# A change to a kernel

A Trainium2 kernel in raw Bass. Each change is traced through the code before it is run; then its result is given, and at the end why.

## The inputs

The reference program's inputs, by name, type and shape:

~~~text
x: float32 [4, 512, 512]
ctx_1024: float32 [4, 512, 256]
L0_attn_w_atten: float32 [1536, 512]
L0_attn_w_proj: float32 [512, 512]
L0_xattn_Wq: float32 [128, 256]
L0_xattn_bq: float32 [128]
L0_xattn_Wk: float32 [128, 256]
L0_xattn_bk: float32 [128]
L0_ffn_W_router: float32 [512, 8]
L0_ffn_We_gate: float32 [8, 512, 352]
L0_ffn_We_up: float32 [8, 512, 352]
L0_ffn_We_down: float32 [8, 352, 512]
L0_ffn_Ws_gate: float32 [512, 704]
L0_ffn_Ws_up: float32 [512, 704]
L0_ffn_Ws_down: float32 [704, 512]
~~~

## The kernel

This version passes the check below. Parts that the changes do not touch are left out, as marked.

~~~python
from contextlib import ExitStack
import numpy as np
import concourse.bass as bass
from concourse import mybir
P = 128
F32 = mybir.dt.float32
F32R = mybir.dt.float32r
I32 = mybir.dt.int32
ALU = mybir.AluOpType
ACT = mybir.ActivationFunctionType
AX_X = mybir.AxisListType.X
BATCHES, TOKENS, DIM = 4, 512, 512
CTX = 256
HEADS, HDIM = 16, 32
EXPERTS, EDIM = 8, 352
SHARED = 2
SLOTS = EXPERTS + SHARED
TT = TOKENS // P
TILES = BATCHES * TT
CC = DIM // P
GROUPS = HEADS * HDIM // P
GH = P // HDIM
STEPS = GROUPS * TT
BT = 256
BA = BT // P
BLOCKS = BATCHES * TOKENS // BT
ROUTED_BLOCKS = 2 * BLOCKS + EXPERTS - 1
SLOT_COLS = (ROUTED_BLOCKS + 1) * BA
GU_SIZE, D_SIZE = SLOTS * 2 * DIM * EDIM, SLOTS * EDIM * DIM
EXP_LAG, DIVIDE_LAG, TURN_LAG, WEIGH_LAG = 1, 2, 3, 4
HCHUNKS = [(f * P, min(P, EDIM - f * P)) for f in range((EDIM + P - 1) // P)]
NF = len(HCHUNKS)
EPS = 1e-5
SCALE = float(HDIM) ** -0.5
MASKED = -1e30
LOWEST = -3e38
def build(nc, x, ctxT, waT, wpT, wqT, wkT, bq, bk, wr, we, cosT, sinT, out):
    with ExitStack() as stack:
        def sb(name, shape, dt=F32):
            return stack.enter_context(nc.sbuf_tensor(name, shape, dt))
        def sem(name):
            return stack.enter_context(nc.semaphore(name))
        acc = sb("acc", [P, TILES, DIM])
        ident = sb("ident", [P, P])
        onehot = sb("onehot", [P, 2, TILES, EXPERTS])
        weight = sb("weight", [P, 2, TILES])
        slot_i = sb("slot_i", [P, 2, TILES], I32)
        first_i = sb("first_i", [P, EXPERTS + 1], I32)
        xn3_d = nc.dram_tensor("xn3_d", [BATCHES * TOKENS, DIM], F32).ap()
        token_d = nc.dram_tensor("token_d", [SLOT_COLS * P, 1], I32).ap()
        y_d = nc.dram_tensor("y_d", [(ROUTED_BLOCKS + 1) * BT, DIM], F32).ap()
        attention = stack.enter_context(ExitStack())
        def sb(name, shape, dt=F32):
            return attention.enter_context(nc.sbuf_tensor(name, shape, dt))
# ... lines 55 to 85 left out
        xn = sb("xn", [P, TT, DIM])
        yT = sb("yT", [P, GROUPS, TOKENS])
        q2 = sb("q2", [P, TOKENS])
        k2 = sb("k2", [P, TOKENS])
# ... lines 90 to 101 left out
        def sb(name, shape, dt=F32):
            return stack.enter_context(nc.sbuf_tensor(name, shape, dt))
# ... lines 104 to 126 left out
                self.sg_done = sem(name + "_sg_done")
                self.h_done = sem(name + "_h_done")
                self.h_hi_done = sem(name + "_h_hi_done")
                self.hT_done = sem(name + "_hT_done")
                self.y_mm = sem(name + "_y_mm")
                self.y_out = sem(name + "_y_out")
        shared = Path("shared")
        picked = sb("picked", [P, 2, 2, DIM])
        pick_i = sb("pick_i", [P, 2, 2], I32)
        tri = sb("tri", [P, P])
        ones = sb("ones", [P, P])
        zero_row = sb("zero_row", [P, DIM])
        tok_i = sb("tok_i", [P, TILES], I32)
        table_zero = sb("table_zero", [P, SLOT_COLS], I32)
        table = sb("table", [P, SLOT_COLS], I32)
        table_cur = sb("table_cur", [P, BA], I32)
        both = sb("both", [P, TILES, EXPERTS])
        tots = sb("tots", [P, TILES, EXPERTS])
        before = sb("before", [P, TILES + 1, EXPERTS])
        steps = sb("steps", [P, EXPERTS, BLOCKS - 1])
        more = sb("more", [P, EXPERTS, BLOCKS - 1])
        nblk = sb("nblk", [P, EXPERTS])
        first = sb("first", [P, EXPERTS + 1])
        first_row = sb("first_row", [P, EXPERTS])
        row = sb("row", [P, TILES, EXPERTS])
        row_k = sb("row_k", [P, 2, TILES])
        place_lo = sb("place_lo", [P, 2, TILES], I32)
        place_hi = sb("place_hi", [P, 2, TILES], I32)
        place_i = sb("place_i", [P, 2, TILES], I32)
        routed = Path("routed")
        shared.loads, routed.loads = 1, BA
        ps = stack.enter_context(nc.psum_tensor("ps", [P, 8, 512], F32))
        S_BANK, T_BANK, O_BANK, QK_BANK, X_BANK = 0, 2, 4, 5, 6
        PROJ_BANKS = (S_BANK, S_BANK + 1, X_BANK, X_BANK + 1)
        NEXT_BANK = QK_BANK
        V_BANKS = (O_BANK, T_BANK, T_BANK + 1, O_BANK)
        XT_BANK, Y_BANK, COUNT_BANK = 3, 5, 7
        VALUES = {3 * t + at: (t, chunks) for t in range(TT) for at, chunks in enumerate(((0, 1), (2,), (3,)))}
        VALUE_COPIES = {3 * t + 3: t for t in range(TT)}
        QK_PLACES = {0: (0, (0, 1)), 1: (0, (2, 3)), 3: (1, (0, 1)), 4: (1, (2, 3))}
        ROPE_PLACES = {2: (0, (0,)), 4: (0, (1,)), 5: (1, (0,)), 7: (1, (1,))}
        CTX_QK = {1: 0, 2: 1}
        LN2_TURNS = {4: (0,), 5: (1,), 7: (2,), 8: (3,)}
        ENERGIES = {10: (0,), 11: (1,), 20: (2,), 21: (3,)}
        E_MAX, E_EXP, E_DIVIDE, E_TURN, E_COPY = 1, 2, 4, 5, 7
        MIXES = {28 + TT * t + c: (t, c) for t in range(TT) for c in range(TT)}
        MIX_ADDS = {28 + TT * t + TT: (t,) for t in range(TT)}
        LN2_SCALES = {0: 0, 1: 1, 2: 2, 3: 3}
        LN3_STATS = {33: 0, 37: 1, 41: 2, 45: 3}
        LN3_VARIANCE = 46
        LN3_SCALES = {48: 0, 49: 1, 50: 2, 51: 3}
        LN3_TURNS = {50: (0,), 51: (1,), 53: (2,), 54: (3,)}
        ROUTES = {56 + t: t for t in range(TT)}
        ROUTE, END_ROUTE = 64, 60
        CROSS_PLACES = END_ROUTE + 2
        NEXT_STATS = {22: (0, 1), 23: (2, 3)}
        NEXT_VARIANCE = 24
        NEXT_SCALES = {26: 0, 27: 1, 29: 2, 30: 3}
        NEXT_TURNS = {40: 0, 42: 1, 44: 2, 46: 3}
        NEXT_QK = 48
        PROJECTIONS = {64 + (GROUPS - 1) * t + g: (t, g) for t in range(TT) for g in range(GROUPS - 1)}
        SPLIT_PLACES = (56, 60, 64, 68, 72, 76)
        EARLY_BLOCKS, EARLY_PERIOD = 5, 7
        EARLY_GU = {1: 0, 2: 1, 3: 2}
        EARLY_TURN = 4
        EARLY_Y = {7: 0, 8: 1}
        EARLY_PLACES = (EARLY_BLOCKS - 1) * EARLY_PERIOD + 10
        COUNT_PLACE = CROSS_PLACES // 2
        def early(place, steps):
            for j in range(EARLY_BLOCKS):
                if place - j * EARLY_PERIOD in steps:
                    yield j, steps[place - j * EARLY_PERIOD]
        def later(steps, by):
            return {place + by: value for place, value in steps.items()}
        def second_ln(b):
            return b * 3 - 1
        def next_ln(b):
            return 1 if isinstance(b, int) and b == 0 else b * 3
        def third_ln(b, last):
            return b * 3 if last else b * 3 + 1
        def route_place(p):
            return END_ROUTE if isinstance(p, int) and p == BATCHES - 1 else ROUTE
        END_LN = 3 * BATCHES - 2
        def queries_keys(place, b, last, table):
            group, at = divmod(place, STEPS)
            if at in table and group + 1 < GROUPS:
                yield (b, group + 1) + table[at]
            if place - NEXT_QK in table and not last:
                yield (b + 1, 0) + table[place - NEXT_QK]
        x_loaded = sem("x_loaded")
        wa_loaded = sem("wa_loaded")
        tables_loaded = sem("tables_loaded")
        w_loaded = sem("w_loaded")
        ctx_loaded = sem("ctx_loaded")
        consts = sem("consts")
        zeroed = sem("zeroed")
        ln_stats = sem("ln_stats")
        ln_var = sem("ln_var")
        ln_rstd = sem("ln_rstd")
        ln_xn = sem("ln_xn")
        ln_tr = sem("ln_tr")
        ln_xnT = sem("ln_xnT")
        v_mm = sem("v_mm")
        v_done = sem("v_done")
        qk_mm = sem("qk_mm")
        qk_used = sem("qk_used")
# ... lines 233 to 271 left out
        count_mm = sem("count_mm")
        d_link = sem("d_link")
        slots_ready = sem("slots_ready")
        table_cleared = sem("table_cleared")
# ... lines 276 to 286 left out
        def pass_wait(eng):
            eng.nop().then_inc(waited, 1)
        W_LOADS = 7
        STACK = 2 * 3 * GH * 16
        ROUTER_LINKS = 19
        ROPE_LINKS = 4
        def weight_chunks(gu, d):
            return ([gu[:, i:i + 2, :] for i in range(0, 2 * CC, 2)] +
                    [d[:, 0:NF - 1, :], d[0:HCHUNKS[-1][1], NF - 1, :]])
        WC = CC + 2
        RAW = 3 * 16
        def block_range(eng, e):
            lo = eng.value_load(first_i[0:1, bass.ds(e, 1)], min_val=0, max_val=ROUTED_BLOCKS - 1)
            hi = eng.value_load(first_i[0:1, bass.ds(e + 1, 1)], min_val=1, max_val=ROUTED_BLOCKS)
            return lo, hi
# ... lines 302 to 305 left out
        NCTX = CTX // P
        block = stack.enter_context(nc.Block())
        @block.sync
        def _(sp):
            sp.dma_start(acc[:, 0:TT, :], x_v[0]).then_inc(x_loaded, 16)
            def load_context(p):
                sp.wait_ge(aT_done, p * TT)
                sp.dma_start(ctx_sb[:], ctx_v[:, bass.ds(p * NCTX, NCTX), :]).then_inc(ctx_loaded, 16)
            def stack_heads(b, g):
                for i, (stacks, parts) in enumerate(((qs, (rope_b, rope_b, rope_a)), (ks, (rope_b, rope_a, rope_b)))):
                    sp.wait_ge(rope_done, b * (2 * GROUPS) + (2 * g + i + 1))
                    for j, part in enumerate(parts):
                        for h in range(GH):
                            sp.dma_start(stacks[j * HDIM:(j + 1) * HDIM, g % 2, h, :].bitcast(F32),
                                         part[i][h * HDIM:(h + 1) * HDIM, :]).then_inc(stacked, 16)
            def store_xn3(p, ln):
                sp.wait_ge(ln_xn, ln * TT + TT)
                sp.dma_start(xn3_v[:, bass.ds(p * TT, TT), :], xn[:]).then_inc(xn3_stored, 16)
            loads = [(wa_loaded, [(wa_sb[:], waT.rearrange("(c p) n -> p c n", p=P))]),
                     (tables_loaded, [(cos_sb[:], cosT), (sin_sb[:], sinT)]),
                     (w_loaded, [(wp_sb[:], wpT.rearrange("(c p) n -> p c n", p=P)),
# ... lines 327 to 329 left out
                                 (bias_sb[:, 0:1], bq), (bias_sb[:, 1:2], bk),
                                 (acc[:, TT:TILES, :], x[TT * P:, :].rearrange("(t p) d -> p t d", p=P))])]
            for loaded, moves in loads:
                if loaded is w_loaded:
                    stack_heads(0, 0)
                for dst, src in moves:
                    sp.dma_start(dst, src).then_inc(loaded, 16)
            gu_v = we[0:GU_SIZE].rearrange("(r p n) -> p r n", p=P, n=EDIM)
            d_v = we[GU_SIZE:GU_SIZE + D_SIZE].rearrange("(r n) -> r n", n=DIM)
            def load_weights(s):
                if not isinstance(s, int) or s:
                    sp.wait_ge(lo_made, s * WC)
                f0, fn = HCHUNKS[-1]
                sp.dma_start(gu_raw[:], gu_v[:, bass.ds(s * (2 * CC), 2 * CC), :]).then_inc(raw_loaded, 16)
                sp.dma_start(d_raw[:, 0:NF - 1, :], d_v[bass.ds(s * EDIM, (NF - 1) * P), :]
                             .rearrange("(f p) n -> p f n", p=P)).then_inc(raw_loaded, 16)
                sp.dma_start(d_raw[0:fn, NF - 1, :], d_v[bass.ds(s * EDIM + f0, fn), :]).then_inc(raw_loaded, 16)
            def beside(b, p, last=False):
                if p is not None:
                    load_context(p)
                for g in range(1, GROUPS):
                    stack_heads(b, g)
                if last:
                    load_weights(0)
                if p is not None:
                    store_xn3(p, third_ln(b, last))
                if not last:
                    stack_heads(b + 1, 0)
# ... lines 358 to 361 left out
            def load_tokens(block):
                sp.dma_start(shared.x[:], xn3_v[:, bass.ds(block * BA, BA), :]).then_inc(shared.x_loaded, 16)
            load_context(BATCHES - 1)
            sp.wait_ge(yT_done, BATCHES * GROUPS)
            load_tokens(0)
            load_weights(1)
# ... lines 368 to 379 left out
            def store_blocks(e):
                lo, hi = block_range(sp, e)
                with sp.Fori(lo, hi) as j:
                    sp.wait_ge(routed.y_out, j * BA + (BA + 2))
                    sp.dma_start(y_d[bass.ds(j * BT, BT), :].rearrange("(a p) d -> p a d", p=P), y_sb[:])\
                        .then_inc(y_stored, 16)
# ... lines 386 to 393 left out
            def store_out(j):
                sp.wait_ge(tile_done, j + 1)
                sp.dma_start(out_v[:, bass.ds(j * BA, BA), :], acc[:, bass.ds(j * BA, BA), :]).then_inc(stored, 16)
# ... lines 397 to 405 left out
        def _(pool):
# ... lines 407 to 417 left out
            def root(ln):
                pool.wait_ge(ln_var, ln + 1)
                nc.gpsimd.tensor_tensor(rstd[:], veps[:], power[:], ALU.pow).then_inc(ln_rstd, 1)
            def rotate(b, g):
                for i in range(2):
                    e = b * (2 * GROUPS) + (2 * g + i)
                    low, high = rope_a[i], rope_b[i]
                    pool.wait_ge(rope_link, e * ROPE_LINKS + 1)
                    nc.gpsimd.tensor_tensor(low[:], low[:], sin_sb[:], ALU.mult).then_inc(rope_sine, 1)
                    pool.wait_ge(rope_link, e * ROPE_LINKS + 4)
                    nc.gpsimd.tensor_tensor(low[:].bitcast(F32R), low[:], high[:], ALU.subtract).then_inc(rope_done, 1)
            def beside(b, last=False):
                if not isinstance(b, int) or b:
                    root(second_ln(b))
                rotate(b, 1)
                rotate(b, 2)
                if not last:
                    root(next_ln(b))
                rotate(b, 3)
                if not isinstance(b, int) or b:
                    root(third_ln(b, last))
                if not last:
                    rotate(b + 1, 0)
# ... lines 441 to 454 left out
            nc.gpsimd.memset(zero_row[:], 0.0).then_inc(consts_b, 1)
            nc.gpsimd.iota(tok_i[:], pattern=[[P, TILES]], base=0, channel_multiplier=1).then_inc(consts_b, 1)
            nc.gpsimd.iota(steps[:], pattern=[[0, EXPERTS], [BT, BLOCKS - 1]], base=BT, channel_multiplier=0,
                           allow_small_or_imprecise_dtypes=True).then_inc(consts_b, 1)
# ... lines 459 to 463 left out
            for k in range(2):
                for t in range(TILES):
                    pool.indirect_dma_start(out=token_d, out_offset=bass.IndirectOffsetOnAxis(
                        ap=place_i[:, k, t:t + 1], axis=0), in_=tok_i[:, t:t + 1], in_offset=None)\
                        .then_inc(table_written, 16)
            pool.wait_ge(table_written, 16 * 2 * TILES)
            pool.dma_start(table[:], token_d.rearrange("(p n) o -> p (n o)", p=P)).then_inc(table_loaded, 16)
            pool.wait_ge(table_loaded, 16)
            def gather(block):
                nc.gpsimd.tensor_copy(table_cur[:], table[:, bass.ds(block * BA, BA)]).then_inc(cur_copied, 1)
                pool.wait_ge(cur_copied, block + 1)
                pass_wait(pool)
                for a in range(BA):
                    pool.indirect_dma_start(out=routed.x[:, a, :], out_offset=None, in_=xn3_d,
                                            in_offset=bass.IndirectOffsetOnAxis(ap=table_cur[:, a:a + 1], axis=0))\
                        .then_inc(routed.x_loaded, 16)
# ... lines 480 to 502 left out
        def _(act):
            def copy_turned(dst, ln, tiles, banks=(X_BANK, X_BANK + 1)):
                for t in tiles:
                    act.wait_ge(ln_tr, ln * TT + t + 1)
                    nc.scalar.copy(dst[:, :, t * P:(t + 1) * P],
                                   ps[:, banks[t % 2], :].rearrange("p (c n) -> p c n", c=CC)).then_inc(ln_xnT, 1)
            def exponentials(b, n, h):
                w = (n % TT + 1) * P
                if h == 0:
                    act.wait_ge(nb_done, b * STEPS + n + 1)
                pr = probs[n % TT][:, h, 0:w]
                nc.scalar.activation(pr, pr, ACT.Exp, bias=nb[:, n % 2, h:h + 1], scale=SCALE,
                                     accum_out=sums[:, n % 2, h:h + 1]).then_inc(exp_done, 1)
            def copy_probsT(b, n, h):
                w = (n % TT + 1) * P
                if n >= 2 and h == 0:
                    act.wait_ge(pv_mm, b * STEPS + n - 1)
                act.wait_ge(pT_mm, b * HEADS * TT + GH * n + h + 1)
                nc.scalar.copy(probsT[n % 2][:, h, 0:w], ps[:, T_BANK + h % 2, 0:w]).then_inc(pT_done, 1)
            def copy_yT(b, n):
                if n % TT == TT - 1:
                    act.wait_ge(pv_mm, b * STEPS + n + 1)
                    nc.scalar.copy(yT[:, n // TT, :], ps[:, O_BANK, :]).then_inc(yT_done, 1)
            def cross(p, ln2, ln3, place):
# ... lines 527 to 536 left out
                for t in ENERGIES.get(place - E_COPY, ()):
                    act.wait_ge(aT_mm, p * TT + t + 1)
                    nc.scalar.copy(attT[:, :, t * P:(t + 1) * P],
                                   ps[:, X_BANK + t % 2, :].rearrange("p (c n) -> p c n", c=TT)).then_inc(aT_done, 1)
                copy_turned(xn_xT, ln3, LN3_TURNS.get(place - 1, ()))
                if place == route_place(p):
                    act.wait_ge(r_shift, p + 1)
                    nc.scalar.activation(r_sc[:], r_t[:], ACT.Exp).then_inc(r_exp, 1)
            def high_part(n, buf, i):
                src, dst = weight_chunks(gu_raw, d_raw)[i], weight_chunks(gu_hi[buf], d_hi[buf])[i]
                nc.scalar.copy(dst, src).then_inc(hi_made, 1)
            def copy_values(b, place):
                if place in VALUE_COPIES:
                    t = VALUE_COPIES[place]
                    act.wait_ge(v_mm, b * TT + t + 1)
                    nc.scalar.copy(v_sb[:, t, :], ps[:, V_BANKS[t], :]).then_inc(v_done, 1)
            def attend(b, p, last=False):
# ... lines 554 to 556 left out
                for r in range(STEPS + WEIGH_LAG):
                    for h in range(GH):
# ... lines 559 to 567 left out
                        if place - 1 in NEXT_TURNS and not last:
                            act.wait_ge(qk_mm, b * (2 * GROUPS) + 2 * GROUPS)
                            copy_turned(xnT, next_ln(b), (NEXT_TURNS[place - 1],), (NEXT_BANK, NEXT_BANK))
                        if place in SPLIT_PLACES and last:
                            if place == SPLIT_PLACES[0]:
                                act.wait_ge(raw_loaded, RAW)
                                act.wait_ge(stacked, BATCHES * GROUPS * STACK)
                            high_part(0, 0, SPLIT_PLACES.index(place))
                    if 0 <= r - WEIGH_LAG < STEPS:
# ... lines 577 to 583 left out
            def split(n, buf):
                act.wait_ge(slot_done, n - 1)
                act.wait_ge(raw_loaded, n * RAW + RAW)
                for i in range(WC):
                    high_part(n, buf, i)
            def turn(path, block):
                for a in range(BA):
                    act.wait_ge(path.x_turned, block * BA + a + 1)
                    nc.scalar.copy(path.xT_hi[:, :, a * P:(a + 1) * P],
                                   ps[:, XT_BANK + a, :].rearrange("p (c n) -> p c n", c=CC)).then_inc(path.xT_hi_done, 1)
            def silu_chunk(path, j, f):
                fn = HCHUNKS[f][1]
                act.wait_ge(path.gu_mm, j * NF + f + 1)
                nc.scalar.activation(sg[0:fn, f, :], ps[0:fn, f, 0:BT], ACT.Silu).then_inc(path.sg_done, 1)
            def hidden_high(path, j, f):
                fn = HCHUNKS[f][1]
                act.wait_ge(path.h_done, j * NF + NF + f + 1)
                nc.scalar.copy(h_hi[0:fn, f, :], hf[0:fn, f, :]).then_inc(path.h_hi_done, 1)
            def silu(path, j):
                for f in range(NF + 1):
                    if f < NF:
                        silu_chunk(path, j, f)
                    if f >= 1:
                        hidden_high(path, j, f - 1)
                turn(path, j + 1)
# ... lines 609 to 636 left out
        def _(pe):
            pe.wait_ge(consts, 3)
            def turn_tile(ln, t, src, bank):
                for c in range(CC):
                    last = nc.tensor.transpose(ps[:, bank, c * P:(c + 1) * P], src[:, t, c * P:(c + 1) * P], ident[:])
                last.then_inc(ln_tr, 1)
            def turn_ln(ln, tiles, src, free):
                for t in tiles:
                    pe.wait_ge(ln_xn, ln * TT + t + 1)
                    if t < 2:
                        pe.wait_ge(free[t][0], free[t][1])
                    else:
                        pe.wait_ge(ln_xnT, ln * TT + t - 1)
                    turn_tile(ln, t, src, X_BANK + t % 2)
            def turn_next(b, t):
                ln = next_ln(b)
                pe.wait_ge(ln_xn, ln * TT + t + 1)
                if t == 0:
                    pe.wait_ge(qk_used, b * (2 * GROUPS) + 2 * GROUPS)
                else:
                    pe.wait_ge(ln_xnT, ln * TT + t)
                turn_tile(ln, t, xn1, NEXT_BANK)
            def project_qk(b, g, i, chunks):
                e = 2 * g + i
                if chunks[0] == 0 and (not isinstance(b, int) or b or e):
                    pe.wait_ge(qk_used, b * (2 * GROUPS) + e)
                for c in chunks:
                    col = i * DIM + g * P
                    last = nc.tensor.matmul(ps[:, QK_BANK, :], wa_sb[:, c, col:col + P], xnT[:, c, :],
                                            start=(c == 0), stop=(c == CC - 1))
                if CC - 1 in chunks:
                    last.then_inc(qk_mm, 1)
            def scores(b, n, h):
                g, i = divmod(n, TT)
                w = max((i + 1) * P, 2 * P)
                if h == 0:
                    pe.wait_ge(stacked, b * (GROUPS * STACK) + (g + 1) * STACK)
                if n or h >= 2:
                    pe.wait_ge(s_masked, b * HEADS * TT + GH * n + h - 1)
                nc.tensor.matmul(ps[:, S_BANK + h % 2, 0:w], qs[:, g % 2, h, i * P:(i + 1) * P],
                                 ks[:, g % 2, h, 0:w],
                                 start=True, stop=True).then_inc(s_mm, 1)
            def turn_probs(b, n, h):
                pe.wait_ge(p_ready, b * HEADS * TT + GH * n + h + 1)
                if n or h >= 2:
                    pe.wait_ge(pT_done, b * HEADS * TT + GH * n + h - 1)
                for j in range(n % TT + 1):
                    last = nc.tensor.transpose(ps[:, T_BANK + h % 2, j * P:(j + 1) * P],
                                               probs[n % TT][:, h, j * P:(j + 1) * P], ident[:])
                last.then_inc(pT_mm, 1)
            def weigh(b, n, j):
                g, i = divmod(n, TT)
                if j == 0:
                    pe.wait_ge(pT_done, b * HEADS * TT + GH * n + GH)
                    if i == 0 and g >= 1:
                        pe.wait_ge(yT_done, b * GROUPS + g)
                for h in range(GH):
                    last = nc.tensor.matmul(ps[h * HDIM:(h + 1) * HDIM, O_BANK, i * P:(i + 1) * P],
# ... lines 695 to 699 left out
            def project_out(b, t, g):
                out_mm = nc.tensor.matmul(ps[:, PROJ_BANKS[t], :], yT[:, g, t * P:(t + 1) * P], wp_sb[:, g, :],
                                          start=(g == 0), stop=(g == GROUPS - 1))
                if g == GROUPS - 1:
                    out_mm.then_inc(proj_mm, 1)
            def project_last(p):
                pe.wait_ge(yT_done, p * GROUPS + GROUPS)
                for t in range(TT):
                    project_out(p, t, GROUPS - 1)
            def cross(p, ln2, ln3, place):
# ... lines 710 to 726 left out
                for t in ENERGIES.get(place - E_TURN, ()):
# ... lines 728 to 731 left out
                    last.then_inc(aT_mm, 1)
                if place in MIXES:
                    t, c = MIXES[place]
                    if c == 0 and t < 2:
                        pe.wait_ge(aT_done, p * TT + TT)
# ... lines 737 to 740 left out
                    if c == TT - 1:
                        mix.then_inc(xm_mm, 1)
                turn_ln(ln3, LN3_TURNS.get(place, ()), xn, [(xm_added, p * TT + TT - 1), (xm_added, p * TT + TT)])
                if place in ROUTES:
                    t = ROUTES[place]
                    pe.wait_ge(ln_xnT, ln3 * TT + TT)
                    for c in range(CC):
# ... lines 748 to 752 left out
            def values(b, place):
                if place in VALUES:
                    t, chunks = VALUES[place]
                    if place == 3 * (TT - 1):
                        pe.wait_ge(v_done, b * TT + 1)
                    for c in chunks:
                        v = nc.tensor.matmul(ps[:, V_BANKS[t], :], xnT[:, c, t * P:(t + 1) * P],
                                             wa_sb[:, c, 2 * DIM:3 * DIM], start=(c == 0), stop=(c == CC - 1))
                    if CC - 1 in chunks:
                        v.then_inc(v_mm, 1)
            def attend(b, p, last=False):
# ... lines 764 to 770 left out
                for r in range(STEPS + WEIGH_LAG):
# ... lines 772 to 777 left out
                    for h in range(GH):
# ... lines 779 to 785 left out
                        if p is not None:
                            values(b, place)
                        if place in PROJECTIONS:
                            t, g = PROJECTIONS[place]
                            if g == 0 and t == 0:
                                if p is None:
                                    pe.wait_ge(w_loaded, 16 * W_LOADS)
                                pe.wait_ge(s_masked, b * (HEADS * TT) + HEADS * TT)
                                pe.wait_ge(yT_done, b * GROUPS + (GROUPS - 1))
                            if g == 0 and t == 2 and p is not None:
                                pe.wait_ge(r_shift, p + 1)
# ... lines 797 to 817 left out
            def turn(path, block):
                pe.wait_ge(path.x_loaded, block * (16 * path.loads) + 16 * path.loads)
                for a in range(BA):
                    for c in range(CC):
                        last = nc.tensor.transpose(ps[:, XT_BANK + a, c * P:(c + 1) * P], path.x[:, a, c * P:(c + 1) * P],
                                                   ident[:])
                    last.then_inc(path.x_turned, 1)
            def gate_up(path, j, buf, f):
                f0, fn = HCHUNKS[f]
                pe.wait_ge(path.h_done, j * NF + f + 1)
                for m in range(2):
                    terms = [(w, xT, m * CC + c, c) for w, xT in ((gu_hi[buf], path.xT_hi), (gu_lo[buf], path.xT_hi),
                                                                  (gu_hi[buf], path.xT_lo)) for c in range(CC)]
                    for i, (w, xT, r, c) in enumerate(terms):
                        last = nc.tensor.matmul(ps[0:fn, f, m * BT:(m + 1) * BT], w[:, r, f0:f0 + fn], xT[:, c, :],
                                                start=(i == 0), stop=(i == len(terms) - 1))
                last.then_inc(path.gu_mm, 1)
            def down(buf, f, a, bank):
                fn = HCHUNKS[f][1]
                for i, (h, w) in enumerate(((h_hi, d_hi[buf]), (h_hi, d_lo[buf]), (h_lo, d_hi[buf]))):
                    last = nc.tensor.matmul(ps[:, bank, :], h[0:fn, f, a * P:(a + 1) * P], w[0:fn, f, :],
                                            start=(f == 0 and i == 0), stop=(f == NF - 1 and i == 2),
                                            skip_group_check=True)
                return last
            def expert(path, j, buf):
                pe.wait_ge(path.xT_done, j * BA + BA)
                for f in range(NF):
                    gate_up(path, j, buf, f)
                turn(path, j + 1)
                pe.wait_ge(path.y_out, j * BA + BA)
                for f in range(NF):
                    pe.wait_ge(path.hT_done, j * NF + f + 1)
                    for a in range(BA):
                        last = down(buf, f, a, Y_BANK + a)
                        if f == NF - 1:
                            last.then_inc(path.y_mm, 1)
            turn(shared, 0)
            for place in range(EARLY_PLACES):
                for half in range(2):
                    cross(BATCHES - 1, END_LN, END_LN + 1, 2 * place + half)
                if place == COUNT_PLACE:
                    pe.wait_ge(consts_b, 6)
                    pe.wait_ge(both_done, 1)
                    flat = both[:].rearrange("p t e -> p (t e)")
                    nc.tensor.matmul(ps[:, COUNT_BANK, 0:P], tri[:], flat, start=True, stop=True)
                    nc.tensor.matmul(ps[:, COUNT_BANK, P:2 * P], ones[:], flat, start=True, stop=True)\
                        .then_inc(count_mm, 1)
                for j, f in early(place, EARLY_GU):
# ... lines 866 to 898 left out
        def _(dve):
# ... lines 900 to 902 left out
            def tile_stats(b, ln, t):
                nc.vector.bn_stats(stats[:, t, :], acc[:, bass.ds(b * TT + t, 1), :]
                                   .rearrange("p o d -> p (o d)")).then_inc(ln_stats, 1)
            def variances(ln):
                per = 2 * TT
                dve.wait_ge(ln_stats, ln * per + TT)
                pass_wait(dve)
                for t in range(TT):
                    nc.vector.bn_aggr(mv[:, t, :], stats[:, t, :]).then_inc(ln_stats, 1)
                dve.wait_ge(ln_stats, ln * per + per)
                nc.vector.tensor_scalar(veps[:], mv[:, :, 1], EPS, None, ALU.add).then_inc(ln_var, 1)
            def scale(dst, b, ln, t):
                if t == 0:
                    if not isinstance(ln, int) or ln:
                        dve.wait_ge(ln_tr, ln * TT)
                    dve.wait_ge(ln_rstd, ln + 1)
                nc.vector.tensor_scalar(dst[:, t, :], acc[:, bass.ds(b * TT + t, 1), :]
                                        .rearrange("p o d -> p (o d)"), mv[:, t, 0:1], rstd[:, t:t + 1],
                                        ALU.subtract, ALU.mult).then_inc(ln_xn, 1)
            swap = [i ^ 1 for i in range(32)]
            def rope(b, g, i, steps):
                e = 2 * g + i
                links = b * (2 * GROUPS * ROPE_LINKS) + e * ROPE_LINKS
                raw, low, high = ps[:, QK_BANK, :], rope_a[i], rope_b[i]
                if 0 in steps:
                    if not isinstance(b, int) or b or g:
                        dve.wait_ge(stacked, b * (GROUPS * STACK) + g * STACK)
                    dve.wait_ge(qk_mm, b * (2 * GROUPS) + e + 1)
                    pass_wait(dve)
                    nc.vector.stream_shuffle(low[:], raw, swap).then_inc(rope_link, 1)
# ... lines 933 to 935 left out
                if 1 in steps:
                    dve.wait_ge(rope_sine, b * (2 * GROUPS) + (e + 1))
                    nc.vector.tensor_tensor(low[:], low[:], high[:], ALU.add).then_inc(rope_link, 1)
                    dve.wait_ge(rope_link, links + 3)
                    nc.vector.tensor_copy(high[:].bitcast(F32R), low[:]).then_inc(rope_link, 1)
            def mask_and_max(b, n, h):
# ... lines 942 to 947 left out
                nc.vector.tensor_tensor_reduce(probs[n % TT][:, h, 0:w], ps[:, S_BANK + h % 2, 0:w],
                                               mask[:, TOKENS - w:], 1.0, LOWEST, ALU.add, ALU.max,
                                               mx[:, n % 2, h:h + 1]).then_inc(s_masked, 1)
                if h == GH - 1:
                    dve.wait_ge(s_masked, b * HEADS * TT + GH * n + GH)
                    nc.vector.tensor_scalar(nb[:, n % 2, :], mx[:, n % 2, :], -SCALE, None, ALU.mult).then_inc(nb_done, 1)
            def divide(b, n, h):
                w = (n % TT + 1) * P
                if h == 0:
                    dve.wait_ge(exp_done, b * HEADS * TT + GH * n + GH)
                    nc.vector.reciprocal(rsum[:, n % 2, :], sums[:, n % 2, :]).then_inc(rsum_done, 1)
                    dve.wait_ge(rsum_done, b * STEPS + n + 1)
                pr = probs[n % TT][:, h, 0:w]
                nc.vector.tensor_scalar(pr, pr, rsum[:, n % 2, h:h + 1], None, ALU.mult).then_inc(p_ready, 1)
            def add_to_residual(b, t, bank, ready, added):
                dve.wait_ge(ready, b * TT + t + 1)
                tile = acc[:, bass.ds(b * TT + t, 1), :].rearrange("p o d -> p (o d)")
                nc.vector.tensor_tensor(tile, tile, ps[:, bank, :], ALU.add).then_inc(added, 1)
            def after_projection(p, ln):
                for t in range(TT):
                    add_to_residual(p, t, PROJ_BANKS[t], proj_mm, proj_added)
                    dve.wait_ge(proj_added, p * TT + t + 1)
                    pass_wait(dve)
                    tile_stats(p, ln, t)
                variances(ln)
            def route(b):
                count = [0]
                def link(ins):
                    count[0] += 1
                    ins.then_inc(r_link, 1)
                    dve.wait_ge(r_link, b * ROUTER_LINKS + count[0])
                def wide(m):
                    return m.unsqueeze(2).to_broadcast([P, TT, EXPERTS])
# ... lines 981 to 984 left out
                dve.wait_ge(r_exp, b + 1)
                link(nc.vector.tensor_reduce(r_m[:], r_sc[:], AX_X, ALU.add))
                link(nc.vector.reciprocal(r_m[:], r_m[:]))
                link(nc.vector.tensor_tensor(r_sc[:], r_sc[:], wide(r_m[:]), ALU.mult))
                def pick(k, values, scratch):
                    tiles = bass.ds(b * TT, TT)
                    link(nc.vector.tensor_reduce(r_m[:], values, AX_X, ALU.max))
                    link(nc.vector.tensor_copy(weight[:, k, tiles], r_m[:]))
                    link(nc.vector.tensor_tensor(scratch, values, wide(r_m[:]), ALU.is_lt))
                    link(nc.vector.scalar_tensor_tensor(out=scratch, in0=scratch, scalar=float(EXPERTS),
                                                        in1=iota8[:], op0=ALU.mult, op1=ALU.add))
                    link(nc.vector.tensor_reduce(r_m[:], scratch, AX_X, ALU.min))
                    link(nc.vector.tensor_tensor(r_oh[:], iota8[:], wide(r_m[:]), ALU.is_equal))
                    link(nc.vector.tensor_copy(onehot[:, k, tiles, :], r_oh[:]))
                pick(0, r_sc[:], r_t[:])
                link(nc.vector.scalar_tensor_tensor(out=r_t[:], in0=r_oh[:], scalar=-2.0, in1=r_sc[:],
                                                    op0=ALU.mult, op1=ALU.add))
                pick(1, r_t[:], r_t[:])
                assert count[0] == ROUTER_LINKS, count
            def cross(p, ln2, ln3, place):
                if place in LN2_SCALES:
# ... lines 1006 to 1015 left out
                for t in ENERGIES.get(place - E_DIVIDE, ()):
# ... lines 1017 to 1019 left out
                    nc.vector.tensor_scalar(att[:, t % 2, :], att[:, t % 2, :], a_rsum[:, t:t + 1], None,
                                            ALU.mult).then_inc(a_ready, 1)
                for t in MIX_ADDS.get(place, ()):
                    add_to_residual(p, t, X_BANK + t % 2, xm_mm, xm_added)
                if place in LN3_STATS:
                    dve.wait_ge(xm_added, p * TT + LN3_STATS[place] + 1)
                    pass_wait(dve)
                    tile_stats(p, ln3, LN3_STATS[place])
                if place == LN3_VARIANCE:
                    variances(ln3)
                if place in LN3_SCALES:
                    scale(xn, p, ln3, LN3_SCALES[place])
                if place == route_place(p):
                    route(p)
            def low_part(n, buf, i):
                dve.wait_ge(hi_made, n * WC + (i + 1))
                src, high, dst = (weight_chunks(gu, d)[i] for gu, d in
                                  ((gu_raw, d_raw), (gu_hi[buf], d_hi[buf]), (gu_lo[buf], d_lo[buf])))
                nc.vector.tensor_tensor(dst, src, high.bitcast(F32), ALU.subtract).then_inc(lo_made, 1)
            def attend(b, p, last=False):
                if p is not None:
# ... lines 1041 to 1051 left out
                            cross(p, second_ln(b), third_ln(b, last), place)
                        if not last:
                            for t in NEXT_STATS.get(place, ()):
                                if t == 0 and p is None:
                                    dve.wait_ge(w_loaded, 16 * W_LOADS)
                                    pass_wait(dve)
                                tile_stats(b + 1, next_ln(b), t)
                            if place == NEXT_VARIANCE:
                                variances(next_ln(b))
                            if place in NEXT_SCALES:
                                scale(xn1, b + 1, next_ln(b), NEXT_SCALES[place])
                        if place in SPLIT_PLACES and last:
                            low_part(0, 0, SPLIT_PLACES.index(place))
            for t in range(TT):
                tile_stats(0, 0, t)
            variances(0)
            for t in range(TT):
                scale(xn1, 0, 0, t)
            dve.wait_ge(tables_loaded, 32)
            for i in range(2):
                rope(0, 0, i, range(2))
            attend(0, None)
            with dve.Fori(1, BATCHES - 1) as b:
                attend(b, b - 1)
            attend(BATCHES - 1, BATCHES - 2, last=True)
            for k in range(2):
                dve.nop().then_inc(picked_used[k], 1)
            for path in (shared, routed):
                dve.nop().then_inc(path.h_done, NF)
                dve.nop().then_inc(path.y_out, BA)
            dve.nop().then_inc(y_stored, 16)
            after_projection(BATCHES - 1, END_LN)
            count = [0]
            def link(ins):
                count[0] += 1
                ins.then_inc(d_link, 1)
                dve.wait_ge(d_link, count[0])
            within = ps[:, COUNT_BANK, 0:P].rearrange("p (t e) -> p t e", e=EXPERTS)
            def count_tokens():
                dve.wait_ge(xn3_stored, 16 * BATCHES + 1)
                nc.vector.tensor_tensor(both[:], onehot[:, 0], onehot[:, 1], ALU.add).then_inc(both_done, 1)
                link(nc.vector.memset(before[:, 0, :], 0.0))
                link(nc.vector.memset(first[:, 0:1], 0.0))
                dve.wait_ge(count_mm, 1)
                dve.wait_ge(consts_b, 6)
                link(nc.vector.tensor_copy(tots[:], ps[:, COUNT_BANK, P:2 * P].rearrange("p (t e) -> p t e", e=EXPERTS)))
                for t in range(TILES):
                    link(nc.vector.tensor_tensor(before[:, t + 1, :], before[:, t, :], tots[:, t, :], ALU.add))
            def place_experts():
                link(nc.vector.tensor_tensor(more[:], before[:, TILES, :].unsqueeze(2)
                                             .to_broadcast([P, EXPERTS, BLOCKS - 1]), steps[:], ALU.is_gt))
                link(nc.vector.tensor_reduce(nblk[:], more[:], AX_X, ALU.add))
                link(nc.vector.tensor_scalar(nblk[:], nblk[:], 1.0, None, ALU.add))
                for e in range(EXPERTS):
                    link(nc.vector.tensor_tensor(first[:, e + 1:e + 2], first[:, e:e + 1], nblk[:, e:e + 1], ALU.add))
                link(nc.vector.tensor_copy(first_i[:], first[:]))
                link(nc.vector.tensor_scalar(first_row[:], first[:, 0:EXPERTS], float(BT), None, ALU.mult))
                link(nc.vector.tensor_tensor(row[:], within, before[:, 0:TILES, :], ALU.add))
                link(nc.vector.tensor_tensor(row[:], row[:], first_row[:].unsqueeze(1)
                                             .to_broadcast([P, TILES, EXPERTS]), ALU.add))
                for k in range(2):
                    link(nc.vector.tensor_tensor(both[:], onehot[:, k], row[:], ALU.mult))
                    link(nc.vector.tensor_reduce(row_k[:, k, :], both[:], AX_X, ALU.add))
                link(nc.vector.tensor_copy(slot_i[:], row_k[:]))
                link(nc.vector.tensor_scalar(place_lo[:], slot_i[:], P - 1, None, ALU.bitwise_and))
                link(nc.vector.tensor_scalar(place_hi[:], slot_i[:], P.bit_length() - 1, None,
                                             ALU.arith_shift_right))
                nc.vector.scalar_tensor_tensor(out=place_i[:], in0=place_lo[:], scalar=float(SLOT_COLS),
                                               in1=place_hi[:], op0=ALU.mult, op1=ALU.add).then_inc(slots_ready, 1)
            def turn(path, block):
                for a in range(BA):
                    dve.wait_ge(path.xT_hi_done, block * BA + a + 1)
                    cols = slice(a * P, (a + 1) * P)
                    nc.vector.tensor_tensor(path.xT_lo[:, :, cols], ps[:, XT_BANK + a, :].rearrange("p (c n) -> p c n", c=CC),
                                            path.xT_hi[:, :, cols].bitcast(F32), ALU.subtract).then_inc(path.xT_done, 1)
            def gate_by_up(path, j, f):
                fn = HCHUNKS[f][1]
                dve.wait_ge(path.sg_done, j * NF + f + 1)
                nc.vector.tensor_tensor(hf[0:fn, f, :], sg[0:fn, f, :], ps[0:fn, f, BT:2 * BT], ALU.mult)\
                    .then_inc(path.h_done, 1)
            def hidden_low(path, j, f):
                fn = HCHUNKS[f][1]
                dve.wait_ge(path.h_hi_done, j * NF + f + 1)
                nc.vector.tensor_tensor(h_lo[0:fn, f, :], hf[0:fn, f, :], h_hi[0:fn, f, :].bitcast(F32),
                                        ALU.subtract).then_inc(path.hT_done, 1)
            def expert(path, j, put):
                for f in range(NF + 1):
                    if f < NF:
                        gate_by_up(path, j, f)
                    if f >= 1:
                        hidden_low(path, j, f - 1)
                turn(path, j + 1)
                for a in range(BA):
                    dve.wait_ge(path.y_mm, j * BA + a + 1)
                    put(a)
            def tile_of(j, a):
                return acc[:, bass.ds(j * BA + a, 1), :].rearrange("p o d -> p (o d)")
            def adder(j, bank):
                def add(a):
                    tile = tile_of(j, a)
                    nc.vector.tensor_tensor(tile, tile, ps[:, bank(a), :], ALU.add).then_inc(shared.y_out, 1)
                return add
            turn(shared, 0)
            for place in range(EARLY_PLACES):
# ... lines 1156 to 1184 left out
                        def store(a):
                            if a == 0:
                                dve.wait_ge(y_stored, j * 16 + 16)
                            nc.vector.tensor_copy(y_sb[:, a, :], ps[:, Y_BANK + a, :]).then_inc(routed.y_out, 1)
# ... lines 1189 to 1191 left out
            with dve.Fori(0, BLOCKS) as j:
                def add(a):
                    tile = tile_of(j, a)
                    nc.vector.tensor_tensor(tile, tile, ps[:, Y_BANK + a, :], ALU.add).then_inc(shared.y_out, 1)
                expert(shared, j + BLOCKS, add)
                dve.wait_ge(shared.y_out, j * BA + (BLOCKS + 2) * BA)
                for k in range(2):
                    for a in range(BA):
# ... lines 1200 to 1202 left out
                        nc.vector.scalar_tensor_tensor(
                            out=tile, in0=picked[:, a, k, :], scalar=weight[:, k, bass.ds(j * BA + a, 1)], in1=tile,
                            op0=ALU.mult, op1=ALU.add).then_inc(acc_link, 1)
                    dve.wait_ge(acc_link, j * (2 * BA) + (k + 1) * BA)
                dve.nop().then_inc(tile_done, 1)
                for a in range(BA):
                    dve.nop().then_inc(picked_used[a], 1)
def rope_tables():
    theta = (1.0 / np.float32(10000.0) ** (np.arange(0, HDIM, 2, dtype=np.float32) / np.float32(HDIM))).astype(np.float32)
    angle = np.outer(np.arange(TOKENS, dtype=np.float32), theta).astype(np.float32)
    by_feature = np.repeat(np.arange(HDIM // 2), 2)
    sign = np.tile(np.array([-1.0, 1.0], np.float32), HDIM // 2)
    cos = np.cos(angle)[:, by_feature].T
    sin = (np.sin(angle)[:, by_feature] * sign).T
    return (np.ascontiguousarray(np.tile(cos, (GH, 1)), np.float32),
            np.ascontiguousarray(np.tile(sin, (GH, 1)), np.float32))
def kernel(**inputs):
# ... lines 1220 to 1240 left out
    args = [nc.dram_tensor(k, v.shape, mybir.dt.from_np(v.dtype), kind="ExternalInput").ap() for k, v in arrays.items()]
    out = nc.dram_tensor("out", (BATCHES * TOKENS, DIM), F32, kind="ExternalOutput").ap()
# ... lines 1243 to 1246 left out
~~~

## The check

Each version is built for the chip and then run in the instruction-level simulator with its race detector on. The run must end, and the outputs must be finite and agree with the reference within bounds. A version can fail by a data race, a semaphore race, a deadlock, NaN or inf, wrong values, a read of memory that it has not written, or a refusal by the build. The simulator fills memory that was never written with NaN and refuses most reads of bytes that still belong to an earlier tile.

## Change 1, to the kernel above

~~~diff
--- before.py
+++ after.py
@@ -169,22 +169,22 @@
         LN2_TURNS = {4: (0,), 5: (1,), 7: (2,), 8: (3,)}
         ENERGIES = {10: (0,), 11: (1,), 20: (2,), 21: (3,)}
         E_MAX, E_EXP, E_DIVIDE, E_TURN, E_COPY = 1, 2, 4, 5, 7
-        MIXES = {28 + TT * t + c: (t, c) for t in range(TT) for c in range(TT)}
-        MIX_ADDS = {28 + TT * t + TT: (t,) for t in range(TT)}
+        MIXES = {34 + TT * t + c: (t, c) for t in range(TT) for c in range(TT)}
+        MIX_ADDS = {34 + TT * t + TT: (t,) for t in range(TT)}
         LN2_SCALES = {0: 0, 1: 1, 2: 2, 3: 3}
-        LN3_STATS = {33: 0, 37: 1, 41: 2, 45: 3}
-        LN3_VARIANCE = 46
-        LN3_SCALES = {48: 0, 49: 1, 50: 2, 51: 3}
-        LN3_TURNS = {50: (0,), 51: (1,), 53: (2,), 54: (3,)}
-        ROUTES = {56 + t: t for t in range(TT)}
-        ROUTE, END_ROUTE = 64, 60
+        LN3_STATS = {39: 0, 43: 1, 47: 2, 51: 3}
+        LN3_VARIANCE = 52
+        LN3_SCALES = {54: 0, 55: 1, 56: 2, 57: 3}
+        LN3_TURNS = {56: (0,), 57: (1,), 59: (2,), 60: (3,)}
+        ROUTES = {62 + t: t for t in range(TT)}
+        ROUTE, END_ROUTE = 66, 66
         CROSS_PLACES = END_ROUTE + 2
         NEXT_STATS = {22: (0, 1), 23: (2, 3)}
         NEXT_VARIANCE = 24
         NEXT_SCALES = {26: 0, 27: 1, 29: 2, 30: 3}
         NEXT_TURNS = {40: 0, 42: 1, 44: 2, 46: 3}
         NEXT_QK = 48
-        PROJECTIONS = {64 + (GROUPS - 1) * t + g: (t, g) for t in range(TT) for g in range(GROUPS - 1)}
+        PROJECTIONS = {65 + (GROUPS - 1) * t + g: (t, g) for t in range(TT) for g in range(GROUPS - 1)}
         SPLIT_PLACES = (56, 60, 64, 68, 72, 76)
         EARLY_BLOCKS, EARLY_PERIOD = 5, 7
         EARLY_GU = {1: 0, 2: 1, 3: 2}
~~~

### Trace

1. The hunk, line by line.
- MIXES moves from places 28..43 to 34..49, and MIX_ADDS from 32, 36, 40, 44 to 38, 42, 46, 50. These use banks 6 and 7 in turn, `acc`, `xm_mm` and `xm_added`.
- LN3_STATS moves to 39, 43, 47, 51, and LN3_VARIANCE from 46 to 52. These use `stats`, `mv`, `veps`, `ln_stats` and `ln_var`.
- LN3_SCALES becomes 54..57 and LN3_TURNS 56, 57, 59, 60. These use `xn`, `ln_xn`, `ln_tr`, `ln_xnT` and banks 6 and 7.
- ROUTES becomes 62..65, ROUTE goes 64 to 66 and END_ROUTE 60 to 66. CROSS_PLACES goes 62 to 68, so COUNT_PLACE goes 31 to 34.
- PROJECTIONS starts at 65 instead of 64, on banks 0, 1, 6, 7.

2. Range of places. `STEPS = GROUPS * TT` = 4*4 = 16, and the loop is `for r in range(STEPS + WEIGH_LAG)` = 20 trips with h in 0..3. That gives places 0..79, each group of heads taking TT*GH = 16 of them. Does the last projection still fit? 65 + 3*3 + 2 = 76, below 80. It is issued.

3. MIX against MIX_ADD. For t=0 the mixes are at 34..37, with `xm_mm` incremented at 37; the add is at 38. For t=3 they are at 46..49 and the add is at 50. Statistics for t=3 come at 51 and wait `xm_added` for p*4+4, which the add at 50 reached. VectorE therefore feeds itself in order here. The mixes wait `aT_done` for p*4+4, fed by copies at ENERGIES + 7, the last at place 28. This closes.

4. LN3 chain on VectorE: variance at 52, scales 54..57. `scale` waits `ln_rstd` for ln+1, which GpSimd gives in `root(ln)` after `pool.wait_ge(ln_var, ln + 1)`. TensorE turns at 56, 57, 59, 60 wait `ln_xn`; ScalarE copies follow one place later, the last at 61. ROUTES at 62 waits `ln_xnT` for ln3*4+4. The forward order inside the branch holds.

5. Route and projection. TensorE issues ROUTES 62..65 before projection t=2, g=0 at 65+6 = 71, which waits `r_shift` for p+1. VectorE routes at 66. The first projection at 65 uses bank 0 and waits for every `s_masked` and for `yT_done` of the first three groups. Part of `route` is left out, including the increment of `r_shift`; the printed order of places gives no cycle here.

6. Does moving the variance cross work on other engines that is queued behind it? GpSimd's `beside` issues, for a middle b:
`rotate(b, 3)`, then `root(third_ln(b, last))`, then `if not last: rotate(b + 1, 0)`.
So GpSimd's rotation for the next batch's group 0 sits behind the wait on LN3's `ln_var`. The old value 46 lay before NEXT_QK = 48, and 52 does not.

7. When does VectorE need that rotation? `queries_keys` yields `(b + 1, 0) + table[place - NEXT_QK]`. With ROPE_PLACES = {2: (0,(0,)), 4: (0,(1,)), 5: (1,(0,)), 7: (1,(1,))} the places are 50, 52, 53, 55. At 50, `rope(b+1, 0, 0, (0,))` waits `qk_mm`, fed by TensorE at 48 and 49, and increments `rope_link`. At 52, `rope(b+1, 0, 0, (1,))` waits:
`dve.wait_ge(rope_sine, b * (2 * GROUPS) + (e + 1))`.

8. Numbers for b = 1 in the loop, p = 0. The rope at 52 has batch 2, e = 0, so it needs `rope_sine` >= 2*8 + 1 = 17. GpSimd has rotated batches 0 and 1 in full: 16 increments. The 17th comes from `rotate(2, 0)`, after `root(third_ln(1, False))` = root(4), which waits `ln_var` >= 5.
Counts on VectorE: `variances(0)` at the start gives 1, next_ln(0)=1 gives 2, second_ln(1)=2 gives 3, next_ln(1)=3 gives 4. The fifth is `variances(ln3)` with ln3=4, now at place 52. No other increment can stand in for it.

9. Everything therefore turns on the order within VectorE's place 52. Part of `attend` is left out. What is printed is `cross(p, second_ln(b), third_ln(b, last), place)`, followed by NEXT_STATS, NEXT_VARIANCE, NEXT_SCALES and SPLIT_PLACES, and then the function ends. No rope call stands after `cross`. The only printed direct rope calls are the initial ones for batch 0, yet batch 2's group 0 must be roped in `attend`. Its call thus lies in the left-out lines above `cross`. With the table at its own places, the rope of place 52 comes before the `variances(ln3)` of place 52.

10. Could a table shifted by `later` avoid this? A positive shift would put the step 1 of i=0 after 52, and then the variance would come first. The rope call with its table is unseen. The printed values fit unshifted use: `qk_mm` is complete at 1, and step 0 is at 2. For i=1, `qk_mm` is complete at 4 and step 0 is at 5. `later` is also a natural fit for the early blocks' tables. This remains the one open point.

11. Following it through: VectorE stops at place 52 on `rope_sine` 17. GpSimd stops in root(4) on `ln_var` 5. The Trainium skill's PSUM page states that VectorE's and GpSimdE's queues are strict FIFO, and each wait here stands in its own engine's stream, so neither passes it. `variances(4)` is never issued and the sine product never starts. TensorE, ScalarE and SP then run dry, as SP's `store_xn3` needs `ln_xn` from place 57.

12. Remaining places. Batch 0 has p None, so there is no LN3 and no cycle. The last attend has no next rotation, so it has none either. In the tail EARLY_PLACES = 38 runs cross 0..75, covering 66. COUNT_PLACE 34 follows cross 68 and 69 on TensorE, after LN3's turns into bank 7 at 57 and 60, whose copies ROUTES has waited for. Parts of `cross` and of the early loop are left out, so their banks are not judged. Nothing printed there fails before step 11's stop.

13. Weighing. The cycle of step 11 arises on every schedule at the first middle batch, b=1, given the rope call ahead of `cross` at unshifted places. It would be met long before the tail. The forecast is a hang, with the unseen rope table as the doubt.

Verdict before the run: it deadlocks (chance of passing: 13 in 100).

### Result

The version deadlocked.

~~~text
DeadlockException: Deadlock detected!
simulate(): machine quiescent with 10 timeline(s) still parked — deadlock:
  Core 0: DVE waits for PL, PL waits for DVE.
  The program has branches, so an instruction said to be still to come may never run.
  Core 0: DVE is stuck at I-7876 (TensorTensor, kernel.py:938): rope_sine (Sem140) is 16 and must be >= 17. PL I-733 (TensorTensor, kernel.py:426) adds 1 on each pass of its loop, and PL is stuck in that loop at I-805; 13 more instructions would add to it.
  Core 0: PL is stuck at I-805 (TensorTensor, kernel.py:420): ln_var (Sem130) is 4 and must be >= 5. DVE I-7179 (TensorScalarPtr, kernel.py:913) adds 1 on each pass of its loop, and DVE is stuck in that loop at I-7876; 6 more instructions would add to it.
  Core 0: ACT is stuck at I-1798 (TensorCopy, kernel.py:521): pT_mm (Sem149) is 107 and must be >= 108. PE I-3552 (Matmult, kernel.py:684) adds 1 on each pass of its loop, and PE is stuck in that loop at I-4161; 127 more instructions would add to it.
  Core 0: PE is stuck at I-4161 (Matmult, kernel.py:676): s_masked (Sem144) is 117 and must be >= 118. DVE I-9750 (ISA, kernel.py:948) ad
~~~

## Trying a fix

Steps 6 to 11 found it: DVE waits for `rope_sine` 17 while PL, in `root`, waits for `ln_var` 5; the cut message agrees. `NEXT_QK` must follow `LN3_VARIANCE` again. Shifting it by the same six places keeps GpSimd's order and the old spacing.

~~~diff
--- before.py
+++ after.py
@@ -184,5 +184,5 @@
         NEXT_SCALES = {26: 0, 27: 1, 29: 2, 30: 3}
         NEXT_TURNS = {40: 0, 42: 1, 44: 2, 46: 3}
-        NEXT_QK = 48
+        NEXT_QK = 54
         PROJECTIONS = {65 + (GROUPS - 1) * t + g: (t, g) for t in range(TT) for g in range(GROUPS - 1)}
         SPLIT_PLACES = (56, 60, 64, 68, 72, 76)
~~~

The next batch's rope places become 56, 58, 59 and 61, all after the variance at 52, so `root` can finish before `rotate(b + 1, 0)` is needed. Their spacing to the LN3 scales and turns is as before the change, and they end before place 64. The risk is a left-out wait tied to the old place, or a second fault in the moved route or in the tail, where `COUNT_PLACE` is now 34. Chance of passing: 82 in 100.

The patched version passed the check.

The pass bears out the cause, with the whole change kept; the places inferred from left-out lines now agree with a run, and the patched version was not run on a chip. "`NEXT_QK` must follow `LN3_VARIANCE`" is too strong: the sine wait at `NEXT_QK + 4` has to follow it. The patch gives up six places of lead for the next batch's queries and keys. GpSimd could instead run `root` between the two rotations of `rotate(b + 1, 0)`; that was not run.

## Why change 1 failed

An engine must not wait for an increment that another engine gives only after it has waited for a later instruction of the first engine. Here VectorE's wait on `rope_sine` stood ahead of the fifth variance, and GpSimd's `beside` puts the wait for that variance ahead of the rotation that raises `rope_sine`; the Trainium skill's debugging page names unsatisfiable semaphore waits as a cause of hangs. Before the change, the variance at 46 stood ahead of all four rope places. A chip would be expected to hang as well; not run.

The trace in hindsight. The forecast of a hang was right. Steps 6 to 8 decided it and hold. Step 9 inferred from left-out lines of `attend` that the rope call precedes `cross`, and step 10 left open whether its table is unshifted. The message supports both readings: VectorE stops in the rope's add before the fifth variance, and an `s_masked` of 117 fits place 52. The failing run stopped before the tail. The patched version ran through it with the change's `COUNT_PLACE` of 34 and passed, so the parts that step 12 did not judge showed no fault there.

To carry over. When a software-pipelined step is moved to a later place, compare its new place with every wait on its own engine that is fed by another engine whose program first waits, directly or through further engines, for the moved step. Here that meant comparing the LN3 variance with the next batch's rope step, given that GpSimd issues the root before the rotation.
